# Softmax-attention section: new turn numbers for the shared PSUM bank, value products spread over the batch boundary, and a new order of work on VectorE, ScalarE and TensorE

A Trainium2 kernel in raw Bass, reviewed for correctness before it was run.

## The reference

~~~python
import numpy as np
import jax
import jax.numpy as jnp
def _softmax(x, axis=-1):
    return jax.nn.softmax(x, axis=axis)
def _gelu(x):
    return jax.nn.gelu(x, approximate=True)
def _silu(x):
    return jax.nn.silu(x)
def _sigmoid(x):
    return jax.nn.sigmoid(x)
def _layernorm(x, axis=-1, eps=1e-05):
    m = jnp.mean(x, axis=axis, keepdims=True)
    v = jnp.var(x, axis=axis, keepdims=True)
    return (x - m) / jnp.sqrt(v + eps)
def _scatter_add(tgt, idx, src, axis=0):
    return tgt.at[idx].add(src)
def _segment_sum(src, seg, n):
    return jax.ops.segment_sum(src, seg, n)
kernel_name = 'mk_macaron_d2_jaxref_r8_f95d7f'
def setup_inputs(seed: int=0):
    np.random.seed(seed)
    _w = jnp.asarray
    def _L0_attn_setup():
        import jax, jax.numpy as jnp
        import numpy as np
        B, T, D, H, R = (4, 512, 128, 16, 32)
        DH = D // H
        key = jax.random.key(seed)
        ks = jax.random.split(key, 5)
        s = 0.02
        return {'x': jax.random.normal(ks[0], (B, T, D), dtype=jnp.float32), 'Wq': jax.random.normal(ks[1], (D, D), dtype=jnp.float32) * s, 'bq': jnp.zeros((D,), dtype=jnp.float32), 'Wd': jax.random.normal(ks[2], (D, R), dtype=jnp.float32) * s, 'bd': jnp.zeros((R,), dtype=jnp.float32), 'Wu': jax.random.normal(ks[3], (R, 2 * D), dtype=jnp.float32) * s, 'bu': jnp.zeros((2 * D,), dtype=jnp.float32), 'Wo': jax.random.normal(ks[4], (D, D), dtype=jnp.float32) * s, 'bo': jnp.zeros((D,), dtype=jnp.float32)}
    _L0_attn_in = _L0_attn_setup()
    def _L0_ffn_setup():
        import jax, jax.numpy as jnp
        import numpy as np
        D_MODEL = 128
        key = jax.random.key(seed)
        k_x, k_w, k_a1, k_a2 = jax.random.split(key, 4)
        x = jax.random.normal(k_x, (4, 256, D_MODEL), dtype=jnp.float32)
        weight = jax.random.normal(k_w, (D_MODEL, D_MODEL), dtype=jnp.float32) * 0.02
        aux_weight1 = jax.random.normal(k_a1, (D_MODEL, D_MODEL), dtype=jnp.float32) * 0.02
        aux_weight2 = jax.random.normal(k_a2, (D_MODEL, D_MODEL), dtype=jnp.float32) * 0.02
        bias = jnp.zeros((D_MODEL,), dtype=jnp.float32)
        return {'x': x, 'weight': weight, 'aux_weight1': aux_weight1, 'aux_weight2': aux_weight2, 'bias': bias}
    _L0_ffn_in = _L0_ffn_setup()
    def _L1_attn_setup():
        import math
        import jax, jax.numpy as jnp
        import numpy as np
        B, C, D = (4, 256, 128)
        DQ = DV = 64
        H = 16
        key = jax.random.key(seed)
        kx, kq, kk, kv, kw = jax.random.split(key, 5)
        x = jax.random.normal(kx, (B, C, D), dtype=jnp.float32)
        Q = jax.random.normal(kq, (DQ, D, H), dtype=jnp.float32) / math.sqrt(D)
        K = jax.random.normal(kk, (DQ, D, H), dtype=jnp.float32) / math.sqrt(D)
        V = jax.random.normal(kv, (DV, D, H), dtype=jnp.float32) / math.sqrt(D)
        W = jax.random.normal(kw, (D, DV, H), dtype=jnp.float32) / math.sqrt(DV)
        return {'x': x, 'Q': Q, 'K': K, 'V': V, 'W': W}
    _L1_attn_in = _L1_attn_setup()
    def _L1_ffn_setup():
        import jax, jax.numpy as jnp
        import numpy as np
        B, N, D = (4, 256, 128)
        SPARSITY = 0.01
        key = jax.random.key(seed)
        k1, k2, k3 = jax.random.split(key, 3)
        x = jax.random.normal(k1, (B, N, D), dtype=jnp.float32)
        spatial = jax.random.normal(k2, (D, D), dtype=jnp.float32) * 0.02
        freq = jnp.fft.fft(spatial, axis=-1)
        k = int(D * SPARSITY)
        mag = jnp.abs(freq)
        kth = jax.lax.top_k(mag, k)[0][:, -1:]
        w_sparse = jnp.where(mag >= kth, freq, 0.0 + 0j)
        bias = jax.random.normal(k3, (D,), dtype=jnp.float32) * 0.01
        return {'x': x, 'w_freq_real': jnp.real(w_sparse).astype(jnp.float32), 'w_freq_imag': jnp.imag(w_sparse).astype(jnp.float32), 'bias': bias}
    _L1_ffn_in = _L1_ffn_setup()
    _d = {'L0_attn_x': _L0_attn_in['x'], 'L0_attn_Wq': _L0_attn_in['Wq'], 'L0_attn_bq': _L0_attn_in['bq'], 'L0_attn_Wd': _L0_attn_in['Wd'], 'L0_attn_bd': _L0_attn_in['bd'], 'L0_attn_Wu': _L0_attn_in['Wu'], 'L0_attn_bu': _L0_attn_in['bu'], 'L0_attn_Wo': _L0_attn_in['Wo'], 'L0_attn_bo': _L0_attn_in['bo'], 'L0_ffn_weight': _L0_ffn_in['weight'], 'L0_ffn_aux_weight1': _L0_ffn_in['aux_weight1'], 'L0_ffn_aux_weight2': _L0_ffn_in['aux_weight2'], 'L0_ffn_bias': _L0_ffn_in['bias'], 'L1_attn_Q': _L1_attn_in['Q'], 'L1_attn_K': _L1_attn_in['K'], 'L1_attn_V': _L1_attn_in['V'], 'L1_attn_W': _L1_attn_in['W'], 'L1_ffn_w_freq_real': _L1_ffn_in['w_freq_real'], 'L1_ffn_w_freq_imag': _L1_ffn_in['w_freq_imag'], 'L1_ffn_bias': _L1_ffn_in['bias']}
    _x0 = _d['L0_attn_x']
    _d['L0_attn_x'] = jax.random.normal(jax.random.fold_in(jax.random.key(seed), 1), (32, 256, 128), dtype=_x0.dtype)
    del _x0
    return _d
def reference(L0_attn_x, L0_attn_Wq, L0_attn_bq, L0_attn_Wd, L0_attn_bd, L0_attn_Wu, L0_attn_bu, L0_attn_Wo, L0_attn_bo, L0_ffn_weight, L0_ffn_aux_weight1, L0_ffn_aux_weight2, L0_ffn_bias, L1_attn_Q, L1_attn_K, L1_attn_V, L1_attn_W, L1_ffn_w_freq_real, L1_ffn_w_freq_imag, L1_ffn_bias):
    def _L0_attn_ref(x, Wq, bq, Wd, bd, Wu, bu, Wo, bo):
        import jax, jax.numpy as jnp
        import numpy as np
        B, T, D, H, R = (4, 512, 128, 16, 32)
        DH = D // H
        b, t = (x.shape[0], x.shape[1])
        q = (x @ Wq + bq).reshape(b, t, H, DH)
        kv = ((x @ Wd + bd) @ Wu + bu).reshape(b, t, H, 2 * DH)
        k, v = (kv[..., :DH], kv[..., DH:])
        q = jax.nn.elu(q) + 1.0
        k = jax.nn.elu(k) + 1.0
        context = jnp.einsum('bthd,bthe->bhde', k, v)
        out = jnp.einsum('bthd,bhde->bthe', q, context)
        k_sum = k.sum(axis=1)
        z = 1.0 / (jnp.einsum('bthd,bhd->bth', q, k_sum) + 1e-06)
        out = out * z[..., None]
        return out.reshape(b, t, D) @ Wo + bo
    def _L0_ffn_ref(x, weight, aux_weight1, aux_weight2, bias):
        import jax, jax.numpy as jnp
        import numpy as np
        D_MODEL = 128
        h = jnp.einsum('btc,cd->btd', x, weight)
        h = jnp.einsum('btc,cd->btd', h, aux_weight1)
        h = jnp.einsum('btc,cd->btd', h, aux_weight2)
        return jnp.tanh(h + bias)
    def _L1_attn_ref(x, Q, K, V, W):
        import math
        import jax, jax.numpy as jnp
        import numpy as np
        B, C, D = (4, 256, 128)
        DQ = DV = 64
        H = 16
        d_query, d_embed, num_heads = Q.shape
        d_value = V.shape[0]
        sq = math.sqrt(d_query / d_embed)
        sv = math.sqrt(d_value / d_embed)
        q = jnp.einsum('qdh,bcd->bhcq', Q, x) * sq
        k = jnp.einsum('qdh,bcd->bhcq', K, x) * sq
        v = jnp.einsum('vdh,bcd->bhcv', V, x) * sv
        att = jnp.einsum('bhcq,bhCq->bhcC', q, k) / d_query
        T = x.shape[1]
        causal = jnp.arange(T)[:, None] >= jnp.arange(T)[None, :]
        att = jnp.where(causal, att, -jnp.inf)
        p = jax.nn.softmax(att, axis=-1)
        y = jnp.einsum('bhcC,bhCv->bhcv', p, v)
        z = jnp.einsum('dvh,bhcv->bcd', W, y) * (math.sqrt(d_embed / d_value) / num_heads)
        return z
    def _L1_ffn_ref(x, w_freq_real, w_freq_imag, bias):
        import jax, jax.numpy as jnp
        import numpy as np
        B, N, D = (4, 256, 128)
        SPARSITY = 0.01
        w = jax.lax.complex(w_freq_real, w_freq_imag)
        x_freq = jnp.fft.fft(x, axis=-1)
        y_freq = jnp.einsum('bnd,do->bno', x_freq, w)
        y = jnp.real(jnp.fft.ifft(y_freq, axis=-1))
        return y + bias
    x = L0_attn_x
    x = x + 0.5 * _L0_ffn_ref(_layernorm(x, axis=-1), L0_ffn_weight, L0_ffn_aux_weight1, L0_ffn_aux_weight2, L0_ffn_bias)
    x = x + _L0_attn_ref(_layernorm(x, axis=-1), L0_attn_Wq, L0_attn_bq, L0_attn_Wd, L0_attn_bd, L0_attn_Wu, L0_attn_bu, L0_attn_Wo, L0_attn_bo)
    x = x + 0.5 * _L0_ffn_ref(_layernorm(x, axis=-1), L0_ffn_weight, L0_ffn_aux_weight1, L0_ffn_aux_weight2, L0_ffn_bias)
    x = x + 0.5 * _L1_ffn_ref(_layernorm(x, axis=-1), L1_ffn_w_freq_real, L1_ffn_w_freq_imag, L1_ffn_bias)
    x = x + _L1_attn_ref(_layernorm(x, axis=-1), L1_attn_Q, L1_attn_K, L1_attn_V, L1_attn_W)
    x = x + 0.5 * _L1_ffn_ref(_layernorm(x, axis=-1), L1_ffn_w_freq_real, L1_ffn_w_freq_imag, L1_ffn_bias)
    return x
_drawn_inputs = setup_inputs
def setup_inputs(seed=0):
    import zlib
    import numpy as np
    out = dict(_drawn_inputs(seed))
    spreads = {'L0_attn_bq': (0.0, 2.0),
     'L0_attn_bd': (0.0, 0.8),
     'L0_attn_bu': (0.0, 0.306),
     'L0_attn_bo': (0.0, 0.1),
     'L0_ffn_bias': (0.0, 0.1)}
    factors = {'L0_attn_Wq': 25.951,
     'L0_attn_Wd': 8.0,
     'L0_attn_Wu': 8.0,
     'L0_ffn_weight': 4.997,
     'L0_ffn_aux_weight1': 4.945,
     'L0_ffn_aux_weight2': 5.054,
     'L1_attn_Q': 8.0,
     'L1_attn_K': 8.0,
     'L1_ffn_bias': 6.131}
    for name, (base, spread) in spreads.items():
        noise = np.random.default_rng([zlib.crc32(name.encode()), seed]).standard_normal(out[name].shape)
        drawn = base * np.exp(spread * noise) if base else spread * noise
        out[name] = jnp.asarray(drawn.astype(out[name].dtype))
    for name, factor in factors.items():
        out[name] = (out[name] * factor).astype(out[name].dtype)
    return out
~~~

## The kernel before

This version passed the check below.

Parts that the change does not touch are left out, as marked.

~~~python
import concourse.bass as bass
import numpy as np
from concourse import mybir
from contextlib import ExitStack
F32 = mybir.dt.float32
F32R = mybir.dt.float32r
BF16 = mybir.dt.bfloat16
ALU = mybir.AluOpType
ACT = mybir.ActivationFunctionType
AX = mybir.AxisListType
B, T, D = 32, 256, 128
P = 128
TILES = B * T // P
BT = T // P
G = 16
GT = TILES // G
GB = B // G
GW = GT * D
H0, R = 16, 32
E0 = D // H0
H, DQ, DV = 16, 64, 64
PAIRS = H // 2
EPS = 1e-5
Z_EPS = 1e-6
MASKED = -3.0e38
SCORE_SCALE = 1.0 / D
OUT_SCALE = 1.0 / H
LEAD = 5
# ... lines 29 to 39 left out
def count(n):
    return n.i * n.step + n.base if isinstance(n, Count) else n
def phases(eng, plan, early={}):
    def turn(stages, t):
# ... lines 44 to 48 left out
    for stages in plan:
        for t in range(-LEAD, 2):
            if t < 0:
                turn(before, G + t)
            if t in early and not before:
                early[t]()
            turn(stages, t)
# ... lines 56 to 64 left out
def batches(eng, batch):
    batch(0, 0, first=True)
    batch(1, 1)
    with eng.Fori(1, B // 2 - 1) as i:
# ... lines 69 to 71 left out
    batch(B - 1, 1, last=True)
def has_batch(b):
    return isinstance(b, Count) or b < B
def above_0(n):
    return isinstance(n, Count) or n > 0
def build(nc, x, Wq, bq, Wd, bd, Wu, bu, Wo, bo, W1, W2, W3, ffn_bias, Q, K, V, W, w_re, w_im, fft_bias, dft, out):
    ctx = ExitStack()
    with ctx:
        def sb(name, shape, dt=F32):
            return ctx.enter_context(nc.sbuf_tensor(name, shape, dt))
        def sem(name):
            return ctx.enter_context(nc.semaphore(name))
# ... lines 84 to 93 left out
        BQ, FFN_B, FFT_B, BO_B, KV_B = 0, D, 2 * D, 3 * D, 4 * D
# ... lines 95 to 128 left out
        pr = sb("pr", [P, 3, 2, 3, P])
        pT = sb("pT", [P, 2, 2, 3, P])
        vv = space[:, 0:2 * BT * H * DV].rearrange("p (r t n) -> p r t n", r=2, t=BT)
        y_ring = space[:, 2 * BT * H * DV:]
        yT = y_ring.rearrange("p (r a t) -> p r a t", r=2, a=PAIRS)
        ps = ctx.enter_context(nc.psum_tensor("ps", [P, 8, 512], F32))
        in_x = [sem(f"in_x{k}") for k in range(3)]; in_ffn = sem("in_ffn")
        in_small = sem("in_small"); in_bias = sem("in_bias"); in_qk = sem("in_qk"); in_vw = sem("in_vw")
        pool_const = sem("pool_const");
        su_pe = sem("su_pe"); su_ev = sem("su_ev"); su_row = sem("su_row"); bias_ready = sem("bias_ready")
        su_hi = sem("su_hi"); su_lo = sem("su_lo"); w_heads_ready = sem("w_heads_ready")
        stats_done = sem("stats_done"); mv_ready = sem("mv_ready")
        pool_step = sem("pool_step"); rstd_ready = sem("rstd_ready")
        shift_ready = sem("shift_ready"); neg_mean_ready = sem("neg_mean_ready")
        xn_ready = sem("xn_ready"); xn_act_ready = sem("xn_act_ready"); tr_done = sem("tr_done"); xT_ready = sem("xT_ready")
        mm_done = sem("mm_done"); th_ready = sem("th_ready"); x_ready = sem("x_ready")
        q_done = sem("q_done"); kv_done = sem("kv_done"); ek_ready = sem("ek_ready"); eq_ready = sem("eq_ready"); v0_ready = sem("v0_ready"); phi_ready = sem("phi_ready")
        ctx_done = sem("ctx_done"); cbd_ready = sem("cbd_ready"); nd_done = sem("nd_done")
        den_ready = sem("den_ready"); zr_ready = sem("zr_ready"); y0_ready = sem("y0_ready"); y0t_done = sem("y0t_done"); yT0_ready = sem("yT0_ready")
        qk_done = sem("qk_done"); qkhi_ready = sem("qkhi_ready"); qklo_ready = sem("qklo_ready")
        s_done = sem("s_done"); max_ready = sem("max_ready"); exp_ready = sem("exp_ready")
        rinv_ready = sem("rinv_ready"); pn_ready = sem("pn_ready"); pt_done = sem("pt_done")
        pTa_ready = sem("pTa_ready"); pTb_ready = sem("pTb_ready")
        pv_done = sem("pv_done"); y_ready = sem("y_ready")
        v_done = sem("v_done"); v_ready = sem("v_ready"); w_done = sem("w_done")
        xhi_ready = sem("xhi_ready"); xlo_ready = sem("xlo_ready")
        z_stats_done = sem("z_stats_done"); z_mv_ready = sem("z_mv_ready"); z_veps_ready = sem("z_veps_ready")
        z_rstd_ready = sem("z_rstd_ready"); z_xn_ready = sem("z_xn_ready"); z_tr_done = sem("z_tr_done")
        z_xT_ready = sem("z_xT_ready"); out_ready = sem("out_ready"); out_done = sem("out_done")
        block = ctx.enter_context(nc.Block())
        FFN_LOADS, SMALL_LOADS, BIAS_LOADS = 3, 8, 5
        X_LOADS = (0, 2, 5, G)
        def xg(g, t=0, n=GT):
            return x_all[:, bass.ds(count(g * GW + t * D), n * D)]
        def xb(b, t=0, n=BT):
            return x_all[:, bass.ds(count(b * (BT * D) + t * D), n * D)]
        LIN_Q, LIN_KV, LIN_C, LIN_N, LIN_O = 1, 2, 4, 5, 7
        kv = ps[:, LIN_KV:LIN_KV + 2, :].rearrange("p b (t n) -> p (b t) n", n=2 * P)
        num_den = ps[:, LIN_N:LIN_N + 2, :].rearrange("p b (t n) -> p (b t) n", n=2 * P)
        BANK_OUT = 5
        V_BANKS, W_BANKS = (4, 7), (0, 6)
        BANK_QK, BANK_S, BANK_X, BANK_T, BANK_Y = 0, 1, 5, 6, 7
        FIRST_V_BANKS = (BANK_X, BANK_T, BANK_Y, BANK_X)
        FFN1, LIN, FFN2, SPEC1 = range(4)
        SOFT = 4 * G
        ACT_TILES = {FFN1: 2, LIN: 2, FFN2: 2, SPEC1: 2}
        X_TURN, LN_TURN, W_TURN, V_TURN, Z_TURN = 1, 2, 2, 5, 6
        def pr_of(p):
            return 0 if p % 2 == 0 else 1 + p % PAIRS // 2 % 2
        W_STEPS = ((0, 6), (6, 12), (12, 16))
        QK_SCALES = (SCORE_SCALE, 1.0)
        @block.sync
        def _(sp):
            def tiles_of(a, b0, b1):
                return a[b0:b1].rearrange("b (t p) d -> p (b t) d", p=P)
            for k, w in enumerate((W1, W2, W3)):
                sp.dma_start(w123_s[:, k, :], w).then_inc(in_ffn, 16)
            for loaded, g0, g1 in zip(in_x, X_LOADS, X_LOADS[1:]):
                if g0 == X_LOADS[2]:
                    for dst, src in ((bd_s[:], bd.unsqueeze(1)), (wd_s[:], Wd), (wu_s[:], Wu), (wq_s[:], Wq), (wo_s[:], Wo),
                                     (wre_s[:], w_re), (wim_s[:], w_im), (dft_s[:].rearrange("p a d -> p (a d)"), dft)):
                        sp.dma_start(dst, src).then_inc(in_small, 16)
                sp.dma_start(x_all[:, g0 * GW:g1 * GW].rearrange("p (t d) -> p t d", d=D), tiles_of(x, g0 * GB, g1 * GB)).then_inc(loaded, 16)
            sp.dma_start(q_raw, Q.rearrange("q d h -> q (d h)")).then_inc(in_qk, 16)
            sp.dma_start(k_raw, K.rearrange("q d h -> q (d h)")).then_inc(in_qk, 16)
            sp.dma_start(v_raw, V.rearrange("q d h -> q (d h)")).then_inc(in_vw, 16)
            sp.dma_start(w_raw, W.rearrange("d v h -> d (v h)")).then_inc(in_vw, 16)
            with sp.Fori(0, G) as i:
                g = Count(i)
                sp.wait_ge(out_ready, count(GB * g + GB))
                sp.dma_start(out[bass.ds(count(g * GB), GB)].rearrange("b (t p) d -> p (b t) d", p=P),
                             xg(g).rearrange("p (t d) -> p t d", d=D)).then_inc(out_done, 16)
            sp.wait_ge(out_done, 16 * G)
        @block.gpsimd
        def _(pool):
            nc.gpsimd.memset(ident[:], 0.0).then_inc(pool_step, 1)
            nc.gpsimd.memset(mask[:], 0.0).then_inc(pool_step, 1)
            nc.gpsimd.memset(head_mask[:], 1.0).then_inc(pool_step, 1)
            nc.gpsimd.memset(half_neg[:], -0.5)
            nc.gpsimd.memset(eps_t[:], EPS)
            nc.gpsimd.memset(minus_1[:], -1.0)
            nc.gpsimd.memset(ones_bf[:], 1.0)
            nc.gpsimd.memset(vones[:], 1.0)
            pool.wait_ge(pool_step, 3)
            nc.gpsimd.affine_select(out=ident[:], in_=ident[:], compare_op=ALU.not_equal, fill=1.0, base=0,
                                    pattern=[[-1, P]], channel_multiplier=1).then_inc(pool_const, 1)
            nc.gpsimd.affine_select(out=mask[:], in_=mask[:], compare_op=ALU.is_ge, fill=MASKED, base=P,
                                    pattern=[[-1, T]], channel_multiplier=1).then_inc(pool_const, 1)
            hm = head_mask[:].rearrange("p a (h e) -> p (a h) e", e=E0)
# ... lines 218 to 260 left out
            inv_std(SOFT + 1, 1, BT)
            def batch(b, jb, first=False, last=False):
                for p in range(PAIRS):
                    scale_probs(b * PAIRS + p, p % 2, pr_of(p))
                    if p == LN_TURN and has_batch(b + 2):
                        inv_std(b + (SOFT + 2), jb, BT)
                    if p == Z_TURN and not first:
                        z_inv_std(b - 1)
            batches(pool, batch)
            z_inv_std(B - 1)
        @block.vector
        def _(dve):
# ... lines 273 to 323 left out
            def g_stats(phase):
                def f(g, j):
                    if phase == FFN1 and isinstance(g, int) and g in X_LOADS:
                        dve.wait_ge(in_x[X_LOADS.index(g)], 16)
                    stats(g + phase * G, lambda t: xg(g, t, 1), GT, j, 0 if phase == FFN1 else g + ((phase - 1) * G + 1))
                return f
            def g_norm(phase):
# ... lines 331 to 373 left out
            phases(dve, [[(3, g_norm(FFN1)), (5, g_stats(FFN1)), (0, add_tanh(0))],
# ... lines 375 to 378 left out
                   early={-2: bias_parts, 1: bias_of_keys_values})
            def ln_soft_stats(b, j):
                stats(b + SOFT, lambda t: xb(b, t, 1), BT, j, 4 * G)
            def ln_soft_norm(b, j):
                normalise(b + SOFT, lambda t: xb(b, t, 1), BT, j)
            def x_low(b, j):
                dve.wait_ge(xhi_ready, count(b + 1))
                nc.vector.tensor_tensor(x_lo[:, j, :], ps[:, BANK_X, 0:T], x_hi[:, j, :].bitcast(F32), ALU.subtract).then_inc(xlo_ready, 1)
            def qk_low(n, j):
                dve.wait_ge(qkhi_ready, count(n + 1))
                if above_0(2 * n - 2):
# ... lines 390 to 392 left out
            def mask_scores(n, j):
                if above_0(2 * n - 2):
                    dve.wait_ge(exp_ready, count(2 * n - 2))
                for h in range(2):
# ... lines 397 to 403 left out
                    last.then_inc(max_ready, 1)
            def inv_sum(n, j):
                dve.wait_ge(exp_ready, count(2 * n + 2))
                if above_0(n - 1):
                    dve.wait_ge(pn_ready, count(n - 1))
                nc.vector.reciprocal(rinv[:, j, :], rsum[:, j, :]).then_inc(rinv_ready, 1)
            def probs_T(n, j):
# ... lines 411 to 413 left out
                nc.vector.tensor_copy(pT[:, j].rearrange("p h b q -> p (h b q)")[:, 0:512],
                                      ps[:, BANK_T, :]).then_inc(pTa_ready, 1)
            def add_z(b, w_after=None):
                dve.wait_ge(w_done, count(b + 1 if w_after is None else w_after))
                nc.vector.tensor_tensor(xb(b), ps[:, BANK_X, 0:BT * D], xb(b), ALU.add).then_inc(x_ready, 1)
            def add_spectral(b, w_after):
                dve.wait_ge(w_done, count(w_after))
                nc.vector.tensor_tensor(xb(b), ps[:, BANK_X, BT * D:], xb(b), ALU.add).then_inc(out_ready, 1)
            def z_stats(b):
                dve.wait_ge(x_ready, count(b + (SOFT + 1)))
                nc.vector.memset(pause[:, 6:7], 0.0)
                for t in range(BT):
                    last = nc.vector.bn_stats(z_bst[:, t, :], xb(b, t, 1))
                last.then_inc(z_stats_done, 1)
                dve.wait_ge(z_stats_done, count(b + 1))
                nc.vector.memset(pause[:, 5:6], 0.0)
                for t in range(BT):
                    last = nc.vector.bn_aggr(z_mv[:, t, :], z_bst[:, t, :])
                last.then_inc(z_mv_ready, 1)
            def z_norm(b):
                dve.wait_ge(z_rstd_ready, count(b + 1))
                if above_0(b):
                    dve.wait_ge(z_tr_done, count(b))
                for t in range(BT):
                    last = nc.vector.tensor_scalar(z_xn[:, t * D:(t + 1) * D], xb(b, t, 1), z_mv[:, t, 0:1],
                                                   z_rstd[:, t:t + 1], ALU.subtract, ALU.mult)
                last.then_inc(z_xn_ready, 1)
            def qk_weights_low():
                for i in range(4):
                    dve.wait_ge(su_hi, count(i + 1))
                    at = slice(512 * (i % 2), 512 * (i % 2) + 512)
                    nc.vector.scalar_tensor_tensor(out=wqk_lo[:, i // 2, at], in0=ps[:, i, :], scalar=QK_SCALES[i // 2],
                                                   in1=wqk_hi[:, i // 2, at].bitcast(F32),
                                                   op0=ALU.mult, op1=ALU.subtract).then_inc(su_lo, 1)
            def v_low():
                for i in range(2):
                    dve.wait_ge(su_hi, count(4 + i + 1))
                    nc.vector.tensor_tensor(v_lo[:, 512 * i:512 * i + 512], ps[:, V_BANKS[i], :],
                                            v_hi[:, 512 * i:512 * i + 512].bitcast(F32), ALU.subtract).then_inc(su_lo, 1)
            ln_soft_stats(0, 0)
            ln_soft_norm(0, 0)
            ln_soft_stats(1, 1)
            qk_weights_low()
            x_low(0, 0)
            v_low()
            ln_soft_norm(1, 1)
            qk_low(0, 0)
            qk_low(1, 1)
            mask_scores(0, 0)
            mask_scores(1, 1)
            def batch(b, jb, first=False, last=False):
                for p in range(PAIRS):
                    n, j = b * PAIRS + p, p % 2
                    if p % 2 == 0:
                        inv_sum(n, j)
                    if p == 0 and above_0(b - 1):
                        z_norm(b - 2)
                    if p == X_TURN + 1 and not last:
                        x_low(b + 1, 1 - jb)
                    if p == LN_TURN and has_batch(b + 2):
                        ln_soft_stats(b + 2, jb)
                    if p == LN_TURN + 3 and has_batch(b + 2):
                        ln_soft_norm(b + 2, jb)
                    if p == Z_TURN and not first:
                        z_stats(b - 1)
                    if p % 2 == 1:
                        inv_sum(n, j)
                    if not (last and p >= PAIRS - 2):
                        qk_low(n + 2, j)
                    if p == W_TURN + 2 and not first:
                        add_z(b - 1)
                        if above_0(b - 1):
                            add_spectral(b - 2, b)
                    if not (first and p == 0):
                        probs_T(n - 1, 1 - j)
                    if p % 2 == 1 and not (last and p == PAIRS - 1):
                        mask_scores(n + 1, 0)
                        mask_scores(n + 2, 1)
            batches(dve, batch)
            z_norm(B - 2)
            probs_T(B * PAIRS - 1, 1)
            add_spectral(B - 2, B)
            add_z(B - 1, B + 1)
            z_stats(B - 1)
            z_norm(B - 1)
            add_spectral(B - 1, B + 2)
        @block.scalar
        def _(act):
            for done, dst, src in ((in_bias, rows[:, FFN_B:FFN_B + D], ffn_bias.unsqueeze(0)), (in_bias, rows[:, BQ:BQ + D], bq.unsqueeze(0)),
                                   (in_bias, rows[:, FFT_B:FFT_B + D], fft_bias.unsqueeze(0)),
                                   (in_bias, rows[:, BO_B:BO_B + D], bo.unsqueeze(0)), (in_bias, rows[:, KV_B:KV_B + 2 * D], bu.unsqueeze(0))):
                act.dma_start(dst, src).then_inc(done, 16)
            act.wait_ge(su_pe, 1)
            nc.scalar.copy(wt_s[:, 0:2, :].rearrange("p a d -> p (a d)"), ps[:, 0, 0:2 * D]).then_inc(su_ev, 1)
            act.wait_ge(su_pe, 2)
            nc.scalar.copy(w23[:], ps[:, 2, 0:D]).then_inc(su_ev, 1)
            act.wait_ge(su_pe, 3)
            nc.scalar.copy(wc[:], ps[:, 3, 0:D]).then_inc(su_ev, 1)
            def small_out():
                act.wait_ge(su_pe, 4)
                nc.scalar.copy(wt_s[0:R, 2, :], ps[0:R, 2, 0:D])
                nc.scalar.copy(abT[:, 0, :], ps[:, 3, 0:D])
                nc.scalar.mul(abT[:, 1, :], ps[:, 3, D:2 * D], -1.0).then_inc(su_ev, 1)
                act.wait_ge(su_pe, 5)
                nc.scalar.copy(wkv[:], ps[:, 4, 0:2 * D])
                nc.scalar.mul(circ[:], ps[:, 2, D:2 * D], 0.5 / D).then_inc(su_ev, 1)
            def qk_weights_high():
                for i in range(4):
                    act.wait_ge(su_pe, count(6 + i))
                    nc.scalar.mul(wqk_hi[:, i // 2, 512 * (i % 2):512 * (i % 2) + 512], ps[:, i, :], QK_SCALES[i // 2]).then_inc(su_hi, 1)
            def v_high():
# ... lines 525 to 543 left out
            def xT_out(phase):
                def f(g, j):
                    act.wait_ge(tr_done, count(g + (phase * G + 1)))
                    if phase == LIN and (isinstance(g, Count) or g >= 2):
                        act.wait_ge(q_done, count(g - 1))
                        act.wait_ge(kv_done, count(g - 1))
                    else:
                        if above_0(g + (phase * G - 1)):
                            act.wait_ge(mm_done, count(g + (phase * G - 1)))
                    nc.scalar.copy(xT[:, j, :], ps[:, 0 if phase == LIN else j, :]).then_inc(xT_ready, 1)
                return f
            def tanh(phase, k):
# ... lines 556 to 579 left out
            phases(act, [[(2, xT_out(FFN1)), (3, act_norm(FFN1)), (1, tanh(FFN1, 0))],
# ... lines 581 to 583 left out
                   early={0: small_out})
            def x_high(b, j):
                act.wait_ge(tr_done, count(b + (SOFT + 1)))
                if above_0(2 * PAIRS * (b - 1)):
                    act.wait_ge(s_done, count(2 * PAIRS * (b - 1)))
                nc.scalar.copy(x_hi[:, j, :], ps[:, BANK_X, 0:T]).then_inc(xhi_ready, 1)
            def qk_high(n, j):
                act.wait_ge(qk_done, count(n + 1))
                if above_0(2 * n - 2):
                    act.wait_ge(s_done, count(2 * n - 2))
                nc.scalar.copy(qk_hi[:, j].rearrange("p s k -> p (s k)"), ps[:, BANK_QK, :]).then_inc(qkhi_ready, 1)
            def exp_head(n, j, h, buf):
                act.wait_ge(max_ready, count(2 * n + (1 + h)))
                if h == 0:
                    kept = n - 1 if buf == 0 else n - 3
                    if above_0(kept):
                        act.wait_ge(pt_done, count(kept))
                    if above_0(n - 1):
                        act.wait_ge(rinv_ready, count(n - 1))
                for qt in range(2):
                    w = (qt + 1) * P
                    at = 2 * h + qt
                    dst = pr[:, buf, h, 0, :] if qt == 0 else pr[:, buf, h, 1:3, :].rearrange("p b k -> p (b k)")
                    last = nc.scalar.activation(dst, ps[:, BANK_S + 2 * j + h, qt * P:qt * P + w], ACT.Exp,
                                                bias=neg_max[:, j, at:at + 1], scale=-1.0, accum_out=rsum[:, j, at:at + 1])
                last.then_inc(exp_ready, 1)
            def probs_T(n, j):
                act.wait_ge(pt_done, count(n + 1))
                if above_0(n - 1):
                    act.wait_ge(pv_done, count(n - 1))
                nc.scalar.copy(pT[:, j].rearrange("p h b q -> p (h b q)")[:, 512:768], ps[:, BANK_Y, j * T:(j + 1) * T]).then_inc(pTb_ready, 1)
            def values_out(b, j, c, bank=BANK_X):
                act.wait_ge(v_done, count(4 * b + (c + 1)))
                if c == 0:
                    if above_0(PAIRS * (b - 1)):
                        act.wait_ge(pv_done, count(PAIRS * (b - 1)))
                nc.scalar.copy(vv[:, j, c % 2, 512 * (c // 2):512 * (c // 2) + 512], ps[:, bank, :]).then_inc(v_ready, 1)
            def y_out(b, jb, p, first=False):
                act.wait_ge(pv_done, count(b * PAIRS + p))
                if p == 1 and above_0(b - 1):
                    act.wait_ge(w_done, count(b - 1))
                at = jb * PAIRS + p - 1
                if at > 0:
                    nc.scalar.copy(y_ring[:, (at - 1) * T:(at + 1) * T], ps[:, BANK_Y, :]).then_inc(y_ready, 1)
                else:
                    if not first:
                        nc.scalar.copy(yT[:, 1, PAIRS - 1, :], ps[:, BANK_Y, 0:T])
                    nc.scalar.copy(yT[:, 0, 0, :], ps[:, BANK_Y, T:2 * T]).then_inc(y_ready, 1)
            def last_y_out():
                act.wait_ge(pv_done, B * PAIRS)
                nc.scalar.copy(yT[:, 1, PAIRS - 1, :], ps[:, BANK_Y, 0:T]).then_inc(y_ready, 1)
            def z_xT_out(b, w_after=None):
                act.wait_ge(z_tr_done, count(b + 1))
                if above_0(b):
                    act.wait_ge(w_done, count(b + 1 if w_after is None else w_after))
                nc.scalar.copy(z_xT[:], ps[:, BANK_X, T:2 * T]).then_inc(z_xT_ready, 1)
            qk_weights_high()
            x_high(0, 0)
            v_high()
            w_out()
            qk_high(0, 0)
            for c in range(2):
                values_out(0, 0, c, FIRST_V_BANKS[c])
            qk_high(1, 1)
            values_out(0, 0, 2, FIRST_V_BANKS[2])
            exp_head(0, 0, 0, 0)
            exp_head(0, 0, 1, 0)
            values_out(0, 0, 3, FIRST_V_BANKS[3])
            def batch(b, jb, first=False, last=False):
                for p in range(PAIRS):
                    n, j = b * PAIRS + p, p % 2
                    if p % 2 == 0:
                        exp_head(n + 1, 1, 0, pr_of(p + 1))
                    if not (last and p >= PAIRS - 2):
                        qk_high(n + 2, j)
                    if p == X_TURN and above_0(b - 1):
                        z_xT_out(b - 2)
                    if p == X_TURN and not last:
                        x_high(b + 1, 1 - jb)
                    if p >= V_TURN and not last:
                        values_out(b + 1, 1 - jb, p - V_TURN)
                    if p == 0 and not first:
                        values_out(b, jb, 3)
                    if not (first and p == 0):
                        probs_T(n - 1, 1 - j)
                    if p % 2 == 0:
                        exp_head(n + 1, 1, 1, pr_of(p + 1))
                    else:
                        if not (last and p == PAIRS - 1):
                            exp_head(n + 1, 0, 0, 0)
                            exp_head(n + 1, 0, 1, 0)
                        y_out(b, jb, p, first)
            batches(act, batch)
            z_xT_out(B - 2)
            probs_T(B * PAIRS - 1, 1)
            last_y_out()
            z_xT_out(B - 1, B + 1)
        @block.tensor
        def _(pe):
            mm, tr = nc.tensor.matmul, nc.tensor.transpose
            wu_kv = wu_s[:].rearrange("r (h s e) -> r s h e", s=2, e=E0)
            pe.wait_ge(pool_const, 3)
            pe.wait_ge(in_ffn, 16 * FFN_LOADS)
            tr(ps[:, 0, 0:D], w123_s[:, 0, :], ident[:])
            tr(ps[:, 0, D:2 * D], w123_s[:, 1, :], ident[:]).then_inc(su_pe, 1)
            pe.wait_ge(su_ev, 1)
            mm(ps[:, 2, 0:D], wt_s[:, 1, :], w123_s[:, 2, :], start=True, stop=True).then_inc(su_pe, 1)
            pe.wait_ge(su_ev, 2)
            mm(ps[:, 3, 0:D], wt_s[:, 0, :], w23[:], start=True, stop=True).then_inc(su_pe, 1)
            pe.wait_ge(su_ev, 3)
            def small_products():
                pe.wait_ge(in_small, 16 * SMALL_LOADS)
                tr(ps[0:R, 2, 0:D], wd_s[:], ident[:])
                cos, sin, nsin = (dft_s[:, k, :] for k in range(3))
                mm(ps[:, 3, 0:D], wre_s[:], cos, start=True, stop=False, skip_group_check=True)
                mm(ps[:, 3, 0:D], wim_s[:], sin, start=False, stop=True, skip_group_check=True)
                mm(ps[:, 3, D:2 * D], wim_s[:], cos, start=True, stop=False, skip_group_check=True)
                mm(ps[:, 3, D:2 * D], wre_s[:], nsin, start=False, stop=True, skip_group_check=True).then_inc(su_pe, 1)
                pe.wait_ge(su_ev, 4)
                for s in range(2):
                    mm(ps[:, 4, s * D:(s + 1) * D], wt_s[0:R, 2, :], wu_kv[:, s], start=True, stop=True)
                for s in range(2):
                    mm(ps[0:1, 7, s * D:(s + 1) * D], bd_s[:], wu_kv[:, s], start=True, stop=True)
                mm(ps[:, 2, D:2 * D], abT[:, 0, :], cos, start=True, stop=False, skip_group_check=True)
                mm(ps[:, 2, D:2 * D], abT[:, 1, :], sin, start=False, stop=True, skip_group_check=True).then_inc(su_pe, 1)
            def qk_weights():
                pe.wait_ge(in_qk, 32)
                for i in range(4):
                    raw = (q_raw, k_raw)[i // 2].rearrange("q (d h) -> q h d", h=H)
                    for h in range(H // 2):
                        last = tr(ps[:, i, h * DQ:(h + 1) * DQ], raw[:, (i % 2) * (H // 2) + h, :], ident[0:DQ, 0:DQ])
                    last.then_inc(su_pe, 1)
            def v_weights():
                pe.wait_ge(in_vw, 32)
                v_h = v_raw.rearrange("v (d h) -> v h d", h=H)
                for h in range(H):
# ... lines 720 to 729 left out
            def transpose(phase):
                def f(g, j):
# ... lines 732 to 734 left out
                    if phase == LIN or isinstance(g, int) and g == 0:
                        if above_0(n):
                            pe.wait_ge(xT_ready, count(n))
                    elif above_0(n - 1):
                        pe.wait_ge(xT_ready, count(n - 1))
                    if phase == FFN2 and isinstance(g, int) and g == 1:
                        pe.wait_ge(phi_ready, 2 * G)
                    for t in range(GT):
                        last = tr(ps[:, 0 if phase == LIN else j, t * P:(t + 1) * P], xn[:, j, t * D:(t + 1) * D], ident[:])
                    last.then_inc(tr_done, 1)
                return f
# ... lines 746 to 825 left out
            def x_transpose(b, j):
                pe.wait_ge(xn_ready, count(b + (SOFT + 1)))
                for t in range(BT):
                    last = tr(ps[:, BANK_X, t * P:(t + 1) * P], xn[:, j, t * D:(t + 1) * D], ident[:])
                last.then_inc(tr_done, 1)
            def qk_product(n, p, jb, j):
# ... lines 832 to 851 left out
            def probs_transpose(n, j, buf, y_calls):
# ... lines 853 to 855 left out
                for k in range(6):
                    if k == 4 and above_0(n):
                        pe.wait_ge(pTb_ready, count(n))
                        pe.wait_ge(y_ready, count(y_calls))
                    to = ps[:, BANK_T, k * P:(k + 1) * P] if k < 4 else ps[:, BANK_Y, j * T + (k - 4) * P:j * T + (k - 3) * P]
                    last = tr(to, pr[:, buf, k // 3, k % 3, :], ident[:])
                last.then_inc(pt_done, 1)
            def values(b, j, c, bank=BANK_X):
                at = slice(512 * (c // 2), 512 * (c // 2) + 512)
                tok = slice((c % 2) * P, (c % 2 + 1) * P)
# ... lines 866 to 868 left out
            def products(n, p, jb, j, half):
                pe.wait_ge(pTa_ready, count(n + 1))
                pe.wait_ge(pTb_ready, count(n + 1))
                for kt in range(BT):
                    for k in range(2):
                        h = 2 * p + k
                        last = mm(ps[k * DV:(k + 1) * DV, BANK_Y, half * T + kt * P:(half + 1) * T], vv[:, jb, kt, h * DV:(h + 1) * DV],
                                  pT[:, j, k, 0:2, :] if kt == 0 else pT[:, j, k, 2, :], start=(kt == 0), stop=(kt == 1),
                                  skip_group_check=True)
                last.then_inc(pv_done, 1)
            def project_out(b, j, steps, only=False):
                pe.wait_ge(y_ready, count(PAIRS // 2 * (b + 1) + 1))
                for k in range(*steps):
                    t, p = k // PAIRS, k % PAIRS
                    last = mm(ps[:, BANK_X, t * D:(t + 1) * D], yT[:, j, p, t * P:(t + 1) * P], wz[:, p, :],
                              start=(p == 0), stop=(p == PAIRS - 1), skip_group_check=True)
                if (only or not above_0(b)) and steps[1] == BT * PAIRS:
                    last.then_inc(w_done, 1)
            def spectral_transpose(b):
                pe.wait_ge(z_xn_ready, count(b + 1))
                for t in range(BT):
                    last = tr(ps[:, BANK_X, T + t * P:T + (t + 1) * P], z_xn[:, t * D:(t + 1) * D], ident[:])
                last.then_inc(z_tr_done, 1)
            def spectral_product(b):
                o = ps[:, BANK_X, BT * D:]
                mm(o.rearrange("p (t d) -> p t d", d=D), ones_bf[:, 0:P],
                   bias_bf[:, FFT_B:FFT_B + D].unsqueeze(1).to_broadcast([P, BT, D]), start=True, stop=False, skip_group_check=True)
                for t in range(BT):
                    last = mm(o[:, t * D:(t + 1) * D], z_xT[:, t * P:(t + 1) * P], circ[:], start=False, stop=True,
                              skip_group_check=True)
                last.then_inc(w_done, 1)
            qk_weights()
            pe.wait_ge(x_ready, 4 * G)
            x_transpose(0, 0)
            v_weights()
            out_weights()
            pe.wait_ge(su_lo, 4)
            pe.wait_ge(xlo_ready, 1)
            pe.wait_ge(su_ev, 6)
            qk_product(0, 0, 0, 0)
            pe.wait_ge(su_lo, 6)
            values(0, 0, 0)
            pe.wait_ge(su_ev, 7)
            values(0, 0, 1, FIRST_V_BANKS[1])
            pe.wait_ge(qklo_ready, 1)
            qk_product(1, 1, 0, 1)
            scores(0, 0, 0)
            values(0, 0, 2, FIRST_V_BANKS[2])
            scores(1, 0, 1)
            pe.wait_ge(v_ready, 1)
            values(0, 0, 3)
            def batch(b, jb, first=False, last=False):
                for p in range(PAIRS):
                    n, j = b * PAIRS + p, p % 2
                    if not (last and p >= PAIRS - 2):
                        pe.wait_ge(qklo_ready, count(n + 2))
                        qk_product(n + 2, (p + 2) % PAIRS, jb if p + 2 < PAIRS else 1 - jb, j)
                    if p == 0 and not first:
                        pe.wait_ge(v_ready, count(4 * b + 3))
                        values(b, jb, 3)
                    if p == X_TURN:
                        pe.wait_ge(v_ready, count(4 * (b + 1)))
                        if not last:
                            x_transpose(b + 1, 1 - jb)
                        if above_0(b - 1):
                            spectral_transpose(b - 2)
                    if p == W_TURN and not first:
                        if not last:
                            pe.wait_ge(xlo_ready, count(b + 2))
                        if above_0(b - 1):
                            pe.wait_ge(z_xT_ready, count(b - 1))
                    if W_TURN <= p < W_TURN + len(W_STEPS) and not first:
                        project_out(b - 1, 1 - jb, W_STEPS[p - W_TURN])
                    if p == W_TURN + len(W_STEPS) - 1 and above_0(b - 1):
                        spectral_product(b - 2)
                    if p == V_TURN and not last:
                        pe.wait_ge(xlo_ready, count(b + 2))
                        if not first:
                            pe.wait_ge(x_ready, count(b + SOFT))
                        if above_0(b - 1):
                            pe.wait_ge(out_ready, count(b - 1))
                    if p > V_TURN and not last:
                        pe.wait_ge(v_ready, count(4 * (b + 1) + (p - V_TURN)))
                    if p >= V_TURN and not last:
                        values(b + 1, 1 - jb, p - V_TURN)
                    if not (first and p == 0):
                        probs_transpose(n - 1, 1 - j, pr_of(p - 1), b * (PAIRS // 2) + p // 2)
                    if p % 2 == 1:
                        if not (last and p == PAIRS - 1):
                            scores(n + 1, jb if p + 1 < PAIRS else 1 - jb, 0)
                            scores(n + 2, jb if p + 2 < PAIRS else 1 - jb, 1)
                        pe.wait_ge(pTb_ready, count(n))
                        if p > 1:
                            products(n - 2, p - 2, jb, 1, 0)
                        elif not first:
                            products(n - 2, PAIRS - 1, 1 - jb, 1, 0)
                        products(n - 1, p - 1, jb, 0, 1)
            batches(pe, batch)
            pe.wait_ge(out_ready, B - 2)
            spectral_transpose(B - 2)
            probs_transpose(B * PAIRS - 1, 1, pr_of(PAIRS - 1), B * PAIRS // 2)
            pe.wait_ge(z_xT_ready, B - 1)
# ... lines 971 to 977 left out
_INS = ["L0_attn_x", "L0_attn_Wq", "L0_attn_bq", "L0_attn_Wd", "L0_attn_bd", "L0_attn_Wu", "L0_attn_bu",
# ... lines 979 to 983 left out
def kernel(**inputs):
# ... lines 985 to 988 left out
    for name in _INS:
        a = np.ascontiguousarray(inputs[name])
        arrays[name] = a
        args.append(nc.dram_tensor(name, a.shape, mybir.dt.from_np(a.dtype), kind="ExternalInput").ap())
    arrays["dft"] = dft_tables()
    args.append(nc.dram_tensor("dft", (D, 3 * D), F32, kind="ExternalInput").ap())
    args.append(nc.dram_tensor("out", (B, T, D), F32, kind="ExternalOutput").ap())
# ... lines 996 to 999 left out
~~~

## The change

The change re-times the software pipeline of the last attention layer so that ScalarE and VectorE reach the work TensorE waits for earlier. The last two value products of a batch move into turns 0 and 1 of the batch itself, so the prologue computes only two value blocks. The copies of attention outputs move to the start of the following even turn. The reciprocal of the softmax sums always comes near the head of a VectorE turn, and the transposes, the output projection and the layer-norm steps get later turns.

~~~diff
--- before.py
+++ after.py
@@ -167,13 +167,13 @@
         num_den = ps[:, LIN_N:LIN_N + 2, :].rearrange("p b (t n) -> p (b t) n", n=2 * P)
         BANK_OUT = 5
         V_BANKS, W_BANKS = (4, 7), (0, 6)
         BANK_QK, BANK_S, BANK_X, BANK_T, BANK_Y = 0, 1, 5, 6, 7
-        FIRST_V_BANKS = (BANK_X, BANK_T, BANK_Y, BANK_X)
+        FIRST_V_BANKS = (BANK_X, BANK_T)
         FFN1, LIN, FFN2, SPEC1 = range(4)
         SOFT = 4 * G
         ACT_TILES = {FFN1: 2, LIN: 2, FFN2: 2, SPEC1: 2}
-        X_TURN, LN_TURN, W_TURN, V_TURN, Z_TURN = 1, 2, 2, 5, 6
+        X_TURN, LN_TURN, W_TURN, V_TURN, Z_TURN = 2, 4, 3, 6, 6
         def pr_of(p):
             return 0 if p % 2 == 0 else 1 + p % PAIRS // 2 % 2
         W_STEPS = ((0, 6), (6, 12), (12, 16))
         QK_SCALES = (SCORE_SCALE, 1.0)
@@ -463,24 +463,21 @@
             mask_scores(1, 1)
             def batch(b, jb, first=False, last=False):
                 for p in range(PAIRS):
                     n, j = b * PAIRS + p, p % 2
-                    if p % 2 == 0:
-                        inv_sum(n, j)
+                    if p == LN_TURN + 3 and has_batch(b + 2):
+                        ln_soft_norm(b + 2, jb)
+                    inv_sum(n, j)
+                    if p == LN_TURN and has_batch(b + 2):
+                        ln_soft_stats(b + 2, jb)
+                    if p == Z_TURN and not first:
+                        z_stats(b - 1)
+                    if not (last and p >= PAIRS - 2):
+                        qk_low(n + 2, j)
                     if p == 0 and above_0(b - 1):
                         z_norm(b - 2)
-                    if p == X_TURN + 1 and not last:
+                    if p == X_TURN and not last:
                         x_low(b + 1, 1 - jb)
-                    if p == LN_TURN and has_batch(b + 2):
-                        ln_soft_stats(b + 2, jb)
-                    if p == LN_TURN + 3 and has_batch(b + 2):
-                        ln_soft_norm(b + 2, jb)
-                    if p == Z_TURN and not first:
-                        z_stats(b - 1)
-                    if p % 2 == 1:
-                        inv_sum(n, j)
-                    if not (last and p >= PAIRS - 2):
-                        qk_low(n + 2, j)
                     if p == W_TURN + 2 and not first:
                         add_z(b - 1)
                         if above_0(b - 1):
                             add_spectral(b - 2, b)
@@ -644,37 +641,38 @@
             qk_high(0, 0)
             for c in range(2):
                 values_out(0, 0, c, FIRST_V_BANKS[c])
             qk_high(1, 1)
-            values_out(0, 0, 2, FIRST_V_BANKS[2])
             exp_head(0, 0, 0, 0)
             exp_head(0, 0, 1, 0)
-            values_out(0, 0, 3, FIRST_V_BANKS[3])
             def batch(b, jb, first=False, last=False):
                 for p in range(PAIRS):
                     n, j = b * PAIRS + p, p % 2
+                    if p % 2 == 0 and p > 0:
+                        y_out(b, jb, p - 1, first)
+                    if p == 0 and not first:
+                        y_out(b - 1, 1 - jb, PAIRS - 1)
+                    if not (last and p >= PAIRS - 2):
+                        qk_high(n + 2, j)
+                    if p == X_TURN and not last:
+                        x_high(b + 1, 1 - jb)
+                    if p == X_TURN and above_0(b - 1):
+                        z_xT_out(b - 2)
                     if p % 2 == 0:
                         exp_head(n + 1, 1, 0, pr_of(p + 1))
-                    if not (last and p >= PAIRS - 2):
-                        qk_high(n + 2, j)
-                    if p == X_TURN and above_0(b - 1):
-                        z_xT_out(b - 2)
-                    if p == X_TURN and not last:
-                        x_high(b + 1, 1 - jb)
+                    if p < 2:
+                        values_out(b, jb, p + 2)
                     if p >= V_TURN and not last:
                         values_out(b + 1, 1 - jb, p - V_TURN)
-                    if p == 0 and not first:
-                        values_out(b, jb, 3)
                     if not (first and p == 0):
                         probs_T(n - 1, 1 - j)
                     if p % 2 == 0:
                         exp_head(n + 1, 1, 1, pr_of(p + 1))
-                    else:
-                        if not (last and p == PAIRS - 1):
-                            exp_head(n + 1, 0, 0, 0)
-                            exp_head(n + 1, 0, 1, 0)
-                        y_out(b, jb, p, first)
+                    elif not (last and p == PAIRS - 1):
+                        exp_head(n + 1, 0, 0, 0)
+                        exp_head(n + 1, 0, 1, 0)
             batches(act, batch)
+            y_out(B - 1, 1, PAIRS - 1)
             z_xT_out(B - 2)
             probs_T(B * PAIRS - 1, 1)
             last_y_out()
             z_xT_out(B - 1, B + 1)
@@ -912,21 +910,18 @@
             values(0, 0, 1, FIRST_V_BANKS[1])
             pe.wait_ge(qklo_ready, 1)
             qk_product(1, 1, 0, 1)
             scores(0, 0, 0)
-            values(0, 0, 2, FIRST_V_BANKS[2])
             scores(1, 0, 1)
-            pe.wait_ge(v_ready, 1)
-            values(0, 0, 3)
             def batch(b, jb, first=False, last=False):
                 for p in range(PAIRS):
                     n, j = b * PAIRS + p, p % 2
                     if not (last and p >= PAIRS - 2):
                         pe.wait_ge(qklo_ready, count(n + 2))
                         qk_product(n + 2, (p + 2) % PAIRS, jb if p + 2 < PAIRS else 1 - jb, j)
-                    if p == 0 and not first:
-                        pe.wait_ge(v_ready, count(4 * b + 3))
-                        values(b, jb, 3)
+                    if p < 2:
+                        pe.wait_ge(v_ready, count(4 * b + (p + 2)))
+                        values(b, jb, p + 2)
                     if p == X_TURN:
                         pe.wait_ge(v_ready, count(4 * (b + 1)))
                         if not last:
                             x_transpose(b + 1, 1 - jb)
~~~

## The check

The check is the build for the chip, then a run in the instruction-level simulator with its race detector on. The run must end, and the outputs must be finite and agree with the reference within bounds. The ways it can end:

A. it passes
B. a data race: two accesses to the same memory (SBUF, PSUM or DRAM) that nothing orders, a PSUM bank conflict among them
C. a semaphore race: a wait that different increments can meet, or an increment or clear that is not ordered with a wait and can change what the wait sees
D. deadlock or hang: instructions wait on each other for ever, whether the build finds the cycle, the simulator stops, or the run times out
E. NaN or inf turns up in an output or on the way
F. wrong values: finite, but they differ from the reference by more than the check allows
G. a read of memory that was never written or still holds another tile's data, or an access out of bounds
H. the build refuses the kernel: no space, an operand or instruction that the hardware rules do not allow, or a check of the builder such as low-precision accumulation
I. the chip stops the program with an error

## The review, before the run

Only the attention section changes. `BANK_X` is the buffer most often reused, so it comes first.

**BANK_X over one batch (PE order).**
- p=0,1: `values(b, jb, p + 2)`.
- p=2: `x_transpose(b+1)` into columns 0:256, then `spectral_transpose(b-2)` into 256:512.
- p=3..5: `project_out(b-1)`, then `spectral_product(b-2)`.
- p=6,7: `values(b+1, .., 0/1)`.

Guards between these phases:
- p=0 waits `v_ready` ≥ 4b+2, p=1 waits 4b+3 and p=2 waits 4b+4. Each names the preceding `values_out`.
- p=3 waits `xlo_ready` ≥ b+2 and `z_xT_ready` ≥ b-1.
- p=6 waits `x_ready` ≥ b+SOFT and `out_ready` ≥ b-1, both met by VectorE at p=5.

These are sound.

**Inside p=2 (least trust).** `x_transpose` increments `tr_done` on its last transpose. PE then goes straight to `spectral_transpose(b - 2)`, which waits only for `z_xn_ready` ≥ b-1, given by `z_norm` at turn 0.

ScalarE used to run `z_xT_out(b - 2)` first. Its wait on `z_tr_done` held the following `x_high` until both transposes had ended. Now `x_high(b + 1, 1 - jb)` comes first and waits only for `tr_done` and an old `s_done`. It reads `ps[:, BANK_X, 0:T]` while PE may still write `ps[:, BANK_X, T + t * P:...]`. No semaphore runs between the two.

The columns are disjoint, but 512 fp32 columns are one bank. The Trainium skill's PSUM page says that two engines on one bank and quadrant collide even at different columns.

A second pair opens too. After `xhi_ready`, VectorE runs `x_low(b + 1)`, now also at p=2, on bank 5. ScalarE goes on to `z_xT_out`, which reads bank 5 as well. The same page counts ScalarE-read against VectorE-read as a collision.

Both pairs need `above_0(b - 1)` and not `last`, so b=2, p=2 is the first occurrence, in the first loop trip. Elsewhere the kernel orders by bank. `probs_transpose` waits `pTb_ready` before writing the other half of `BANK_Y`. `project_out` leaves `w_done` to `spectral_product`, which keeps `add_z` off the bank while PE writes it.

**y_ready.** `y_out(b, p-1)` at the head of even turn p raises it to 4b+p/2, and PE wants `b*4 + p//2` in the same turn. ScalarE needs `pv_done` from PE's turn p-1 and, at p=2 with `above_0(b - 1)`, `w_done` ≥ b-1 from PE's previous batch. After the loop, `y_out(B-1, 1, 7)` reaches 4B and `last_y_out` 4B+1. Safe.

**Prologue.** `probs_transpose(0)` reuses `BANK_T` after PE has waited `v_ready` ≥ 3, so `values_out(0,0,1)` has read it. `values(0,0,2)` waits for 2. Safe.

**First batch, p=6.** `qk_product(8)` reads `x_hi[:,1]` and `x_lo[:,1]` before the `V_TURN` wait. It has waited `qklo_ready` ≥ 8, raised by `qk_low(7)` at VectorE turn 5, after `x_low(1)` at turn 2 in the same queue. Safe.

**vv.** Blocks c=0,1 are complete by `v_ready` 4b+2, before the products of pair 0. Blocks c=2,3 are complete by p=2, before pair 4 at p=5. The overwrite of a slot waits `pv_done` at c=0. Safe.

**Deadlock.** `inv_sum(n)` at the head of turn n needs exponentials from ScalarE turn n-1. `x_low` at turn 2 needs `x_high` at turn 2, which needs PE turn 2 and `values_out(b, 3)` at turn 1. `add_z` at turn 5 needs PE turn 5. No cycle found.

**Layer norm.** Statistics at 4 and normalise at 7 still alternate, and the transpose follows in the next batch's turn 2. `z_norm` at turn 0 precedes the spectral transpose at turn 2. Safe.

**Numerics, shapes, space.** No formula, tile or dtype changes.

What remains open is whether the detector judges PSUM by bank or only by overlapping bytes. The existing waits suggest by bank.

A 17%, B 73%, C 2%, D 4%, E 1%, F 1%, G 1%, H 0.5%, I 0.5%.
Forecast: B.

## The result

The version failed with a data race.

~~~text
PsumBankConflict: PSUM bank conflict (core 0): Activation READ(ps) and the earlier PE WRITE(ps) both use PSUM bank 5, partitions 0-31, and nothing orders them: the earlier instruction is PE instruction #1565 and engine Activation is only synchronized with PE instructions through #1563. Two engines may not access one 2048-byte PSUM bank within the same 32-partition quadrant at the same time, reads included and whether or not their bytes overlap (here partitions 0-127 on PE and 0-127 on Activation): the bank is one single-ported RAM per partition and the hardware does not arbitrate. On trn2 the NEFF runs to completion and NRT reports TRAINIUM_NC_ERROR_TYPE_PSUM_COLLISION (NRT_EXEC_COMPLETED_WITH_ERR, code 1004), a colliding read can return corrupted data and a colliding Activation or DVE write is mostly dropped; measured for every pairing of a PE write, an Activation read or write and a DVE read or write in one block, clean across quadrants and across banks. Order the two with a semaphore wait, or put them on different banks. (neuron-cc's scheduler fences such pairs, in a pass concourse does not run; Tile serializes the accesses to each PSUM bank.)
Prior Instruction I-6965 :  PE Matmult out=[dt.float32@ps_set+2944:[[4096, 128], [1, 128]]] in=[dt.float32@ident_set:[[128, 128], [1, 128]], dt.float32@z_xn_set+128:[[256, 128], [1, 128]]] start_tensor_calc=True stop_tensor_calc=True is_transpose=True tile_size=(128, 128) tile_position=(0, 0)  update:S[z_tr_done]++1
Current Instruction I-4509 : ACT TensorCopy wait:S[s_done]>=R[Activation_tmp_4437] out=[dt.float32r@x_hi_set+256:[[512, 128], [1, 256]]] in=[dt.float32@ps_set+2560:[[4096, 128], [1, 256]]]  update:S[xhi_ready]++1
~~~

## The repair

A later version passed the same check. Against the failing version:

~~~diff
--- before.py
+++ after.py
@@ -266,18 +266,20 @@
                         inv_std(b + (SOFT + 2), jb, BT)
                     if p == Z_TURN and not first:
                         z_inv_std(b - 1)
             batches(pool, batch)
             z_inv_std(B - 1)
         @block.vector
         def _(dve):
             nc.vector.memset(bias_bf[:], 0.0)
             nc.vector.memset(kvrow[:], 0.0)
+            for k in range(6):
+                nc.vector.memset(pause[:, k:k + 1], 0.0)
             steps = [0]
             def rowstep(ins):
                 steps[0] += 1
                 ins.then_inc(su_row, 1)
                 dve.wait_ge(su_row, count(steps[0]))
             def split(cur, at, n):
                 for part in range(3):
                     piece = bias_bf[32 * part:32 * part + 1, at:at + n]
                     rowstep(nc.vector.tensor_copy(piece, cur))
@@ -647,22 +649,22 @@
             def batch(b, jb, first=False, last=False):
                 for p in range(PAIRS):
                     n, j = b * PAIRS + p, p % 2
                     if p % 2 == 0 and p > 0:
                         y_out(b, jb, p - 1, first)
                     if p == 0 and not first:
                         y_out(b - 1, 1 - jb, PAIRS - 1)
                     if not (last and p >= PAIRS - 2):
                         qk_high(n + 2, j)
+                    if p == X_TURN and above_0(b - 1):
+                        z_xT_out(b - 2)
                     if p == X_TURN and not last:
                         x_high(b + 1, 1 - jb)
-                    if p == X_TURN and above_0(b - 1):
-                        z_xT_out(b - 2)
                     if p % 2 == 0:
                         exp_head(n + 1, 1, 0, pr_of(p + 1))
                     if p < 2:
                         values_out(b, jb, p + 2)
                     if p >= V_TURN and not last:
                         values_out(b + 1, 1 - jb, p - V_TURN)
                     if not (first and p == 0):
                         probs_T(n - 1, 1 - j)
                     if p % 2 == 0:
~~~

## Which parts matter

Each of these was run through the same check:

- only the part of the repair at lines 275 to 275 (from `steps = [0]`) of the failing version: failed with a data race, as before
- only the part of the repair at lines 656 to 659 (from `if p == X_TURN and not last:`) of the failing version: passed the check

## Why

**The fault.** At `p == X_TURN`, TensorE issues two groups of transposes into PSUM bank 5 (`BANK_X`). First comes `x_transpose(b + 1, 1 - jb)` into columns 0:256, then `spectral_transpose(b - 2)` into columns 256:512. The last transpose of the first group raises `tr_done`. The last transpose of the second raises `z_tr_done`.

The change put ScalarE's two reads of that bank in this order:

- `x_high(b + 1, 1 - jb)`
- `z_xT_out(b - 2)`

`x_high` waits for `tr_done` and for an old `s_done`, and neither says anything about the second group. On the TensorE side the second group waits only for `z_xn_ready`. `z_norm(b - 2)` raises that in turn 0, so nothing holds the second group until ScalarE has read. `x_high` can therefore read bank 5 while the spectral transposes write it.

**The message.** The numbers identify the pair.

- The PE output `ps_set+2944` is 5·512 + 384, which is bank 5 at column T + P. Its input is `z_xn_set+128` and it updates `z_tr_done`. It is the t=1 transpose of `spectral_transpose`.
- The Activation source `ps_set+2560` is 5·512, columns 0:256 of bank 5. Its destination is `x_hi`, and it updates `xhi_ready`, so it is `x_high`.
- Activation is synchronized through PE #1563 and the conflict is with #1565. This fits #1563 being the last transpose of `x_transpose`, which raises `tr_done`, with the two spectral transposes as #1564 and #1565.
- The destination `x_hi_set+256` in a row of 512 is slot 1, so `1 - jb` is 1 and `jb` is 0.

The spectral transposes need `above_0(b - 1)`, and `x_high` needs `not last`. The two therefore first meet in a batch after `batch(1, 1)`. The lines that form the loop trips are left out, so the exact trip is not counted here.

The columns do not overlap, but the check judges by bank and quadrant.

**Before the change.** ScalarE ran `z_xT_out(b - 2)` first. Its wait on `z_tr_done` covered both groups of transposes, because TensorE issues `x_transpose` before `spectral_transpose`. `x_high` came next in the same queue and inherited that order without a wait of its own on `z_tr_done`.

**The repair.** Moving the two lines

`if p == X_TURN and above_0(b - 1):`
`z_xT_out(b - 2)`

back ahead of `x_high` is what cures it. Run alone, this part passed. It is a real ordering and does not merely silence the check: ScalarE does not read bank 5 until `z_tr_done` shows that all four transposes have completed.

The same move closes a second pair that the tool did not report. In the failing order, `xhi_ready` let VectorE's `x_low` read bank 5 while ScalarE's `z_xT_out` read it too. With `z_xT_out` first, `xhi_ready` is raised only after both ScalarE copies. A wait on `z_tr_done` added to `x_high` alone would answer the reported pair but leave this one open (not run).

The new `pause` memsets in VectorE's setup touch no PSUM and add no semaphore. Run alone, they failed with a data race as before, so they have nothing to do with this fault.

**Not settled.** The runs do not show whether the check would have reported the `x_low` against `z_xT_out` pair on its own. They also do not show why the `pause` memsets were added. The new turn numbers, the moved value products and the later `y_out` all remain in the version that passed, so none of them is a fault for this check.

## On a chip

Yes, whenever the two accesses overlap in time: the Trainium skill's PSUM page says the hardware does not arbitrate, that two engines on one bank and quadrant raise a collision error even at disjoint columns (the run ends with status 1004), and that a colliding read mostly returns wrong data, which here would enter `x_hi`. The tool message agrees, though it says only that a colliding read can return corrupted data; no chip run of this kernel is shown.

## The review in hindsight

The review was right in letter and in cause. It named the pair the tool then reported: `x_high` reading columns 0:T of `BANK_X` against `spectral_transpose` writing the upper half.

The deciding step was to ask what had ordered the two before: "Its wait on `z_tr_done` held the following `x_high` until both transposes had ended." That turned a harmless-looking swap of two ScalarE calls into the loss of an order. It then applied the rule by bank instead of by bytes.

Its remaining doubt, whether the detector judges by bank or by overlapping bytes, is answered by the message: "whether or not their bytes overlap". The second pair it named, `x_low` against `z_xT_out`, follows from the code but was not reported; the output shown holds one conflict. Its placing of the first occurrence at b=2 agrees with slot 1 of `x_hi`, although the loop lines that would prove it are left out. No real flaw shows in the parts it cleared: all of them remain in the version that passed.

## What to carry to other kernels

When calls are reordered within one engine's queue, list every wait each moved call used to perform and find which later calls relied on it without waiting themselves. For PSUM, do this per bank and quadrant: if one engine fills two halves of a bank and signals each half separately, a reader on another engine released by the first signal can collide with the write of the second half, unless something else orders the two. Check reader against reader as well, since two engines that read the same quadrant of one bank also need an order.
